# A change to a kernel

A Trainium2 kernel in raw Bass. Each change is traced through the code before it is run; then its result is given, and at the end why.

## The inputs

From the reference program:

~~~python
kernel_name = 'mk_seq_postln_d1_jaxref_r8_d94f27'
~~~

The reference program's inputs, by name, type and shape:

~~~text
L0_attn_hidden_states: float32 [1, 1024, 512]
L0_attn_in_proj_w: float32 [18560, 512]
L0_attn_conv_w: float32 [10240, 1, 4]
L0_attn_conv_b: float32 [10240]
L0_attn_dt_bias: float32 [128]
L0_attn_A_log: float32 [128]
L0_attn_D: float32 [128]
L0_attn_norm_w: float32 [8192]
L0_attn_out_proj_w: float32 [512, 8192]
L0_ffn_weight: float32 [512, 512]
L0_ffn_bias: float32 [512]
~~~

## The kernel

This version passes the check below. Parts that the changes do not touch are left out, as marked.

~~~python
from contextlib import ExitStack
import concourse.bass as bass
import concourse.mybir as mybir
import numpy as np
F32 = mybir.dt.float32
BF16 = mybir.dt.bfloat16
ALU = mybir.AluOpType
ACT = mybir.ActivationFunctionType
AX_X = mybir.AxisListType.X
P = 128
L, HID, NH, HD, G, NS, KC = 1024, 512, 128, 64, 8, 128, 4
DIN = NH * HD
NCH = L // P
KH = HID // P
UPG = DIN // G // P
HPG = NH // G
UNITS = G * UPG
# ... lines 18 to 38 left out
PROLOGUE_ITEMS = ["b", "c", "x", "cb", "bn"]
ITEMS_PER_GROUP = sum(len(bank_items(v, False, False)) for v in range(UPG))
BANK_BASE = (len(PROLOGUE_ITEMS) + sum(len(bank_items(v, True, False)) for v in range(UPG))
             - ITEMS_PER_GROUP)
EPILOGUE_ITEMS = ["a", "var"] + ["o"] * 4
def bank_count(g, v, item, first, last, nth=0):
    base = len(PROLOGUE_ITEMS) if first else ITEMS_PER_GROUP * g + BANK_BASE
    before = sum(len(bank_items(u, first, last)) for u in range(v))
    if v == UPG:
        return base + before + EPILOGUE_ITEMS.index(item) + nth + 1
    return base + before + bank_items(v, first, last).index(item) + 1
class Event:
    def __init__(self, sem, per=1, start=0):
        self.sem, self.per, self.start = sem, per, start
    def at(self, n, i=None):
        i = self.per if i is None else i + 1
        return self.per * (n - self.start) + i
def build(nc, a):
    with ExitStack() as ctx:
# ... lines 58 to 61 left out
        def sem(name):
            return ctx.enter_context(nc.semaphore(name))
# ... lines 64 to 68 left out
        raw = sb("raw", [P, 2 * HID])
        rawo = sb("rawo", [P, HID])
        ws = sb("ws", [P, 2, 2, 2, HID], BF16)
        wo = sb("wo", [P, 2, UPG, HID], BF16)
        ys = sb("ys", [P, 2, UPG, L], BF16)
        bcraw = sb("bcraw", [P, HID])
        par = sb("par", [P, 4, 8])
        bcpar = sb("bcpar", [P, 2, 5])
        xpad = sb("xpad", [P, PAD + L])
        xT = sb("xT", [P, 2, L])
# ... lines 79 to 88 left out
        xsf = sb("xsf", [P, L])
        xdf = sb("xdf", [P, L])
        xs = sb("xs", [P, 2, NCH, P], BF16)
        xd = sb("xd", [P, 2, NCH, P], BF16)
        st = sb("st", [P, NCH, P])
        sts = sb("sts", [P, 2, NCH, P], BF16)
        eb = sb("eb", [P, L])
        yt = sb("yt", [P, L])
        ssq = sb("ssq", [P, L])
        csg = sb("csg", [SELK, L], BF16)
        hp = sb("hp", [P, 4, NCH, HPG])
# ... lines 100 to 103 left out
        ones = sb("ones", [P, 1])
        eps = sb("eps", [P, 1])
        sd = sb("sd", [P, NCH])
        rstd = sb("rstd", [P, NCH])
        small = sb("small", [P, 16])
        pa = [psum("pa0", 512), psum("pa1", 512)]
        pb = psum("pb", L)
        pc = [psum("pc0", 512), psum("pc1", 512)]
        pd = psum("pd", L)
        bank_full = [sem("bank0_full"), sem("bank1_full")]
# ... lines 114 to 120 stand in the diff
        bcw_hi, bcw_split = sem("bcw_hi"), sem("bcw_split")
        conv = event("conv", 3, -1)
        x_ready = event("x_ready", 1, -1)
        bc_conv, bc_silu = sem("bc_conv"), sem("bc_silu")
        bc_hi, bc_lo = sem("bc_hi"), sem("bc_lo")
        ct_ready = sem("ct_ready")
        xtr = event("xtr")
        xs_f, xd_f = event("xs_f"), event("xd_f")
        xs_hi, xs_lo = event("xs_hi"), event("xs_lo")
        xd_hi, xd_lo = event("xd_hi"), event("xd_lo")
        pc_full = event("pc_full", 6)
        relu = event("relu", 4)
        expd = event("expd", 4)
        ebd = event("ebd", 2)
        glm, gl_hi, gl_lo = event("glm", 4), event("gl_hi", 4), event("gl_lo", 4)
        states = event("states")
        scan = event("scan", NCH - 1)
        st_hi, st_lo = event("st_hi"), event("st_lo")
        ydiag = event("ydiag", 4)
        yoff = event("yoff")
        y_off, y_diag, y_sum, y_gate = (event("y_off"), event("y_diag"), event("y_sum"),
# ... lines 142 to 152 left out
        hp_dram, cs_dram = a["hp_dram"], a["cs_dram"]
# ... lines 154 to 165 left out
        T = [acc[:].rearrange("p c n -> p (c n)")[:, i * L:(i + 1) * L] for i in range(4)]
# ... lines 167 to 193 left out
        def _(sp):
            def before():
                for dst, src in ((identf[:], a["identf"]), (identb[:], a["identb"]),
                                 (tri[:], a["tri"]), (e127, a["e127"]), (sel[:], a["sel"]),
                                 (raw[:, 0:HID], a["dt_w"]),
                                 (dtb, a["dt_bias"].unsqueeze(0).broadcast_to([P, NH])),
                                 (alog, a["A_log"].unsqueeze(0).broadcast_to([P, NH]))):
                    sp.dma_start(dst, src).then_inc(cin, 16)
                sp.dma_start(stage.rearrange("p (k t) -> p k t", k=KH),
                             a["hT"].rearrange("(k p) t -> p k t", p=P)).then_inc(cin2, 16)
                load_bc(0, 0)
            def load_bc(g, i):
                if not (isinstance(g, int) and g == 0 and i == 0):
                    sp.wait_ge(bcw_split, 2 * g + i)
                sp.dma_start(bcraw[:], bc_w[2 * g + i]).then_inc(bcraw_in, 16)
                if i == 0:
                    if not (isinstance(g, int) and g == 0):
                        sp.wait_ge(bc_conv, 6 * g)
                    sp.dma_start(bcpar[:], bc_pars[g]).then_inc(bcpar_in, 16)
            def load_group(g, first=False):
# ... lines 214 to 224 stand in the diff
                    sp.wait_ge(s_dve, 2)
                    for k in range(3):
                        if k:
                            sp.wait_ge(wsplit.sem, k)
                        sp.dma_start(raw[:], w_sets[k]).then_inc(raw_in, 16)
                        if k < 2:
                            sp.dma_start(par[:, k], pars[k]).then_inc(par_in, 16)
                        if k == 1:
                            load_bc(0, 1)
                    sp.wait_ge(s_dve, SETUP_DVE_HP)
                    sp.wait_ge(s_act, 10)
                    sp.dma_start(hp_dram.rearrange("g p k c h -> p g (k c h)"),
                                 hpx.rearrange("p g k c h -> p g (k c h)")).then_inc(s_hp, 16)
                    for i in range(SPLITS):
                        sp.dma_start(cs_dram[:, i * HPG:(i + 1) * HPG, :],
# ... lines 240 to 244 left out
                if v in (0, 3) and not last:
                    load_bc(g + 1, (0, 3).index(v))
                if not (last and v == UPG - 1):
                    sp.wait_ge(wsplit.sem, wsplit.at(n + 1))
                    sp.dma_start(raw[:], w_sets[n + 3]).then_inc(raw_in, 16)
                if not (first and v == 0):
                    sp.wait_ge(wo_lo.sem, wo_lo.at(n - 1))
                sp.dma_start(rawo[:], wo_w[n]).then_inc(rawo_in, 16)
                if not (last and v >= UPG - 2):
                    sp.dma_start(par[:, (v + 2) % 4], pars[n + 2]).then_inc(par_in, 16)
            def after():
                sp.wait_ge(bank_full[1], bank_count(G - 1, UPG - 1, "z", False, True))
                sp.dma_start(hid, a["hidden"].rearrange("(c p) n -> p c n", p=P)).then_inc(f_in, 16)
                sp.dma_start(fw, a["ffn_w"].rearrange("(c p) n -> p c n", p=P)).then_inc(f_in, 16)
                sp.dma_start(fbias, a["ffn_bias"].unsqueeze(0).broadcast_to([P, HID])).then_inc(f_in, 16)
                for c in range(NCH):
                    sp.wait_ge(fo_ready, c + 1)
                    sp.dma_start(a["out"][c * P:(c + 1) * P, :], acc[:, c]).then_inc(f_out, 16)
                sp.wait_ge(f_out, 16 * NCH)
            walk(sp, step, before, after)
        @block.tensor
        def _(pe):
# ... lines 267 to 302 left out
            def cb_items(g, count_cb, count_bn):
                pe.wait_ge(bc_lo, 2 * g + 2)
                pe.wait_ge(bc_hi, 2 * g + 2)
                for b in range(2):
# ... lines 307 to 311 left out
                    last.then_inc(bank_full[b], 1)
                for b in range(2):
# ... lines 314 to 317 left out
                    last.then_inc(bank_full[b], 1)
            def step(g, v, prologue=False, first=False, last=False):
                n = UPG * g + v
                if prologue:
                    for i, item in enumerate("bc"):
                        pe.wait_ge(bcw_split, i + 1)
                        for b in range(2):
                            project(bank(b, i + 1), bcw[:, 0], bcw[:, 1], b).then_inc(bank_full[b], 1)
                    pe.wait_ge(wsplit.sem, wsplit.at(-1))
                    for b in range(2):
                        project(bank(b, 3), ws[:, 1, 0, 0], ws[:, 1, 1, 0], b).then_inc(bank_full[b], 1)
                    cb_items(0, 4, 5)
                    return
                def count(item):
                    return bank_count(g, v, item, first, last)
                w = ws[:, v % 2]
                def broadcast(i):
                    b, half = i % 2, i % 2
                    if v == 0 and i == 0:
                        pe.wait_ge(csg_in, 16 * (g + 1))
                    if i >= 2:
                        pe.wait_ge(relu.sem, relu.at(n, i - 2))
                    elif not (first and v == 0):
                        pe.wait_ge(ebd.sem, ebd.at(n - 1, i))
                    h = 2 * v + (i // 2)
                    if i < 4:
                        which = sel[:, h, 0:1].broadcast_to([SELK, P])
                    else:
                        which = sel[:, 2 * v:2 * v + 2].rearrange("k h d -> k (h d)")
                    pe.matmul(pc[b][:], which, csg[:, half * HALF:(half + 1) * HALF],
                              start=True, stop=True).then_inc(pc_full.sem, 1)
                def diagonal(i):
                    head, half = i // 2, i % 2
                    pe.wait_ge(gl_lo.sem, gl_lo.at(n, i))
                    if i == 0:
                        pe.wait_ge(xs_lo.sem, xs_lo.at(n))
                        pe.wait_ge(xs_hi.sem, xs_hi.at(n))
                        if not (first and v == 0):
                            pe.wait_ge(y_diag.sem, y_diag.at(n - 1))
                    r = slice(head * HD, (head + 1) * HD)
                    for c in range(4):
                        k, t = 4 * half + c, slice(c * P, (c + 1) * P)
                        m = three(pd[r, k * P:(k + 1) * P], xs[:, 0, k, r], xs[:, 1, k, r],
                                  gl[:, i, 0, t], gl[:, i, 1, t], True, True)
                    m.then_inc(ydiag.sem, 1)
                def out_tile(b):
                    if b == 0 and v in (1, 5):
                        pe.wait_ge(y_hi.sem, y_hi.at(n - 2))
                        pe.wait_ge(y_lo.sem, y_lo.at(n - 2))
                        pe.wait_ge(wo_lo.sem, wo_lo.at(n - 2))
                    if v in range(1, 5):
                        out_half(bank(b, count("o")), 2 * (v - 1) + b, 4).then_inc(bank_full[b], 1)
                    else:
                        out_half(bank(b, count("a")), 2 * ((v - 5) % UPG) + b,
# ... lines 372 to 389 stand in the diff
                for c in range(NCH):
# ... lines 391 to 399 stand in the diff
                for c in range(NCH - 1):
# ... lines 401 to 407 stand in the diff
                    diagonal(i)
                if v in (2, 4) and not last:
                    i = (2, 4).index(v)
                    pe.wait_ge(bcw_split, 2 * (g + 1) + i + 1)
                    for b in range(2):
                        project(bank(b, count("bc")), bcw[:, 0], bcw[:, 1], b).then_inc(bank_full[b], 1)
# ... lines 414 to 417 left out
            def out_half(out, tile, u0):
                t = slice(tile * P, (tile + 1) * P)
                for u in range(u0, u0 + 4):
                    m = three(out, ys[:, 0, u, t], ys[:, 1, u, t], wo[:, 0, u], wo[:, 1, u],
                              u == u0, u == u0 + 3)
                return m
            def y_from_state(g, v, m):
                pe.wait_ge(st_lo.sem, st_lo.at(m))
                pe.wait_ge(st_hi.sem, st_hi.at(m))
                if v == 1:
                    pe.wait_ge(ct_ready, g + 1)
                for c in range(1, NCH):
                    t = slice(c * P, (c + 1) * P)
                    k = three(pb[:, t], sts[:, 0, c], sts[:, 1, c], cT[:, 0, t], cT[:, 1, t],
                              True, True)
                k.then_inc(yoff.sem, 1)
            def variance(g, count):
                n = UPG * g
                pe.wait_ge(y_ssq.sem, y_ssq.at(n - 1))
                for b in range(2):
# ... lines 438 to 441 left out
                    m.then_inc(bank_full[b], 1)
            def after():
                n = UNITS
                def count(item, nth=0):
                    return bank_count(G - 1, UPG, item, False, True, nth)
                y_from_state(G, 0, n - 1)
                for b in range(2):
                    out_half(bank(b, count("a")), NCH - 2 + b, 0).then_inc(bank_full[b], 1)
# ... lines 450 to 452 left out
                pe.wait_ge(wo_lo.sem, wo_lo.at(n - 1))
                for tile in range(NCH):
                    b = tile % 2
                    out_half(bank(b, count("o", tile // 2)), tile, 4).then_inc(bank_full[b], 1)
# ... lines 457 to 479 left out
        def _(act):
            A = act.activation
            def before():
# ... lines 483 to 485 left out
                A(ws[:, 0, 0, 0], raw[:, 0:HID], ACT.Copy).then_inc(s_act, 1)
# ... lines 487 to 492 left out
                A(csp[:, 0], pb[:], ACT.Copy).then_inc(s_act, 1)
# ... lines 494 to 500 left out
            def set_hi(k, parity):
                act.wait_ge(raw_in, 16 * (k + 1))
                A(ws[:, parity, 0], raw[:].rearrange("p (a n) -> p a n", a=2),
                  ACT.Copy).then_inc(w_hi, 1)
# ... lines 505 to 507 left out
            def bc_conv_in(b, i, count, g):
                act.wait_ge(bank_full[b], count)
# ... lines 510 to 512 left out
            def bc_take(g, i, count, n, first):
                if n is not None:
                    act.wait_ge(conv.sem, conv.at(n))
# ... lines 516 to 525 left out
            def x_take(k, vk, count, b):
                if b == 0:
                    act.wait_ge(par_in, 16 * (k + 1))
                act.wait_ge(bank_full[b], count)
                A(xpad[:, PAD + b * HALF:PAD + (b + 1) * HALF], pa[b][:], ACT.Copy)
                A(xT[:, vk % 2, b * HALF:(b + 1) * HALF], pa[b][:], ACT.Identity,
                  bias=par[:, vk % 4, KC:KC + 1],
                  scale=par[:, vk % 4, KC - 1:KC]).then_inc(bank_free[b], 1)
            def wo_high(m, vm):
                act.wait_ge(rawo_in, 16 * (m + 1))
                A(wo[:, 0, vm], rawo[:], ACT.Identity, scale=par[:, vm % 4, 6:7]).then_inc(wo_hi.sem, 1)
            def keep_half(b, tile, count):
                act.wait_ge(bank_full[b], count)
                A(accg[:, tile], pa[b][:], ACT.Copy).then_inc(bank_free[b], 1)
            def bn_take(count):
                for b in range(2):
                    act.wait_ge(bank_full[b], count)
                    A(bnat[:, b].rearrange("p c n -> p (c n)"), pa[b][:].bitcast(BF16),
                      ACT.Copy).then_inc(bank_free[b], 1)
            def gate_parts(m, vm):
                act.wait_ge(y_gate.sem, y_gate.at(m))
                A(ys[:, 0, vm], yt[:], ACT.Copy).then_inc(y_hi.sem, 1)
                A(eb[:], yt[:], ACT.Square).then_inc(y_sq.sem, 1)
            def spread(g, count):
                for b in range(2):
                    act.wait_ge(bank_full[b], count)
                    A(sd[:, 4 * b:4 * b + 4], pa[b][:, 0:4], ACT.Sqrt, bias=eps[:],
                      scale=1.0 / (DIN // G)).then_inc(bank_free[b], 1)
            def step(g, v, prologue=False, first=False, last=False):
                n = UPG * g + v
                if prologue:
# ... lines 557 to 559 left out
                    act.wait_ge(bank_full[1], 1)
# ... lines 561 to 568 left out
                    act.wait_ge(conv.sem, conv.at(-1))
                    A(xT[:, 0], xT[:, 0], ACT.Silu).then_inc(x_ready.sem, 1)
                    bn_take(5)
                    return
                def count(item):
                    return bank_count(g, v, item, first, last)
                def decay(i):
                    b, head, half = i % 2, i // 2, i % 2
                    act.wait_ge(pc_full.sem, pc_full.at(n, i))
                    if i >= 2:
                        act.wait_ge(gl_lo.sem, gl_lo.at(n, i - 2))
                    elif not (first and v == 0):
                        act.wait_ge(gl_lo.sem, gl_lo.at(n - 1, i + 2))
                    for c in range(4):
                        m = A(ex[:, b, c * P:(c + 1) * P], pc[b][:, c * P:(c + 1) * P], ACT.Relu,
                              bias=hp[:, 2, 4 * half + c, 2 * v + head:2 * v + head + 1], scale=-1.0)
                    m.then_inc(relu.sem, 1)
                    act.wait_ge(relu.sem, relu.at(n, i))
                    A(ex[:, b], ex[:, b], ACT.Exp, scale=-1.0).then_inc(expd.sem, 1)
                def matrix_hi(i):
                    act.wait_ge(glm.sem, glm.at(n, i))
                    if not (first and v == 0):
                        act.wait_ge(ydiag.sem, ydiag.at(n - 1, i))
                    A(gl[:, i, 0], ex[:, i % 2], ACT.Copy).then_inc(gl_hi.sem, 1)
                x_next = not (last and v == UPG - 1)
                keep = v >= 5 or (v == 0 and not first)
                keep_tile = 2 * ((v - 5) % UPG)
# ... lines 596 to 626 stand in the diff
                    keep_half(1, keep_tile + 1, count("a"))
# ... lines 628 to 633 stand in the diff
                    act.wait_ge(conv.sem, conv.at(n))
                    A(xT[:, (v + 1) % 2], xT[:, (v + 1) % 2], ACT.Silu).then_inc(x_ready.sem, 1)
                if not (first and v == 0):
                    act.wait_ge(y_ssq.sem, y_ssq.at(n - 1))
                for b in range(2):
                    act.wait_ge(pc_full.sem, pc_full.at(n, 4 + b))
                    A(eb[:, b * HALF:(b + 1) * HALF], pc[b][:], ACT.Exp).then_inc(ebd.sem, 1)
                act.wait_ge(scan.sem, scan.at(n))
                if not (first and v == 0):
                    act.wait_ge(yoff.sem, yoff.at(n - 1))
                A(sts[:, 0, 1:].rearrange("p c n -> p (c n)"),
                  st[:, 1:].rearrange("p c n -> p (c n)"), ACT.Copy).then_inc(st_hi.sem, 1)
                if v in (2, 4) and not last:
                    bc_take(g + 1, (2, 4).index(v), count("bc"), n, False)
                if v == 0 and not first:
                    spread(g, count("var"))
                if v == UPG - 1 and not last:
                    bn_take(count("bn"))
            def after():
# ... lines 653 to 660 stand in the diff
                spread(G, count("var"))
                for c in range(2 * NCH):
                    act.wait_ge(f_var, c + 1)
                    A(small[:, 15:16], small[:, 7:8], ACT.Sqrt, bias=eps[:]).then_inc(f_sd, 1)
            walk(act, step, before, after)
        @block.vector
        def _(dve):
# ... lines 668 to 672 left out
            def before():
                dve.wait_ge(s_act, 1)
                dve.tensor_tensor(hs[:, 1].rearrange("p k t -> p (k t)"), stage,
                                  hs[:, 0].rearrange("p k t -> p (k t)"), ALU.subtract).then_inc(s_dve, 1)
                dve.wait_ge(s_act, 2)
                made[0] = 1
                chain(dve.tensor_tensor(ws[:, 0, 1, 0], raw[:, 0:HID], ws[:, 0, 0, 0], ALU.subtract))
                dve.wait_ge(s_pe, 1)
                chain(dve.tensor_tensor(chunks(T[0]), chunks(pb[:]), over_chunks(dtb), ALU.add))
# ... lines 682 to 690 left out
                chain(dve.scalar_tensor_tensor(T[1], T[1], 1.0, T[2], ALU.add, ALU.mult))
                chain(dve.tensor_scalar(T[0], T[0], 0.0, None, ALU.max))
                chain(dve.scalar_tensor_tensor(T[0], T[1], 2.0, T[0], ALU.mult, ALU.add))
                chain(dve.scalar_tensor_tensor(chunks(T[1]), chunks(T[0]), -1.0, over_chunks(alog),
                                               ALU.mult, ALU.mult))
# ... lines 696 to 702 left out
                chain(dve.tensor_tensor(T[3], pd[:], T[2], ALU.subtract))
                assert made[0] == SETUP_DVE_DIFF
                chain(dve.tensor_tensor(res1, pb[:], csp[:, 0], ALU.subtract))
                assert made[0] == SETUP_DVE_R1
                dve.wait_ge(s_act, 9)
                chain(dve.tensor_tensor(res2, res1, csp[:, 1], ALU.subtract))
                assert made[0] == SETUP_DVE_R2
                chain(dve.tensor_copy(by_group(0), chunk_group_head(T[0])))
                chain(dve.tensor_tensor(by_group(1), chunk_group_head(T[0]), chunk_group_head(T[3]),
# ... lines 712 to 728 stand in the diff
                conv_taps(bcT[:], bcpar[:, i], bc_conv, 3 * (2 * g + i))
            def cb_take(g, count):
                for b in range(2):
                    dve.wait_ge(bank_full[b], count)
                    m = dve.tensor_tensor(cbm[:, 4 * b:4 * b + 4],
                                          pa[b][:].rearrange("p (c n) -> p c n", c=4),
                                          tri[:].unsqueeze(1).broadcast_to([P, 4, P]), ALU.mult)
                    m.then_inc(bank_free[b], 1)
            def ct_take(g):
                dve.wait_ge(bc_lo, 2 * g + 2)
                dve.wait_ge(bc_hi, 2 * g + 2)
                dve.tensor_copy(cT[:].rearrange("p s t -> p (s t)"),
                                cnext[:].rearrange("p s t -> p (s t)")).then_inc(ct_ready, 1)
            def gate_diag(m, vm):
                if not (isinstance(m, int) and m == 0):
                    dve.wait_ge(y_sq.sem, y_sq.at(m - 1))
                    dve.wait_ge(y_lo.sem, y_lo.at(m - 1))
# ... lines 746 to 766 stand in the diff
                dve.tensor_tensor(yt[:], yt[:], zT[:], ALU.mult).then_inc(y_gate.sem, 1)
            def add_out(tile, b, count):
                dve.wait_ge(bank_full[b], count)
                dve.tensor_tensor(accg[:, tile], accg[:, tile], pa[b][:], ALU.add).then_inc(bank_free[b], 1)
                dve.wait_ge(bank_free[b], count)
                dve.scalar_tensor_tensor(acc[:, tile], accg[:, tile], rstd[:, tile:tile + 1],
                                         acc[:, tile], ALU.mult, ALU.add).then_inc(acc_sum, 1)
# ... lines 774 to 778 left out
            def step(g, v, prologue=False, first=False, last=False):
                n = UPG * g + v
                if prologue:
                    bc_conv_of(0, 0, 1)
                    bc_conv_of(0, 1, 2)
                    x_conv(-1, -1, 3)
                    cb_take(0, 4)
                    ct_take(0)
                    return
                def count(item):
                    return bank_count(g, v, item, first, last)
                x_next = not (last and v == UPG - 1)
                started = not (first and v == 0)
                add = v in range(1, 5) and not first
                def times(kind, dst, ev, used):
                    if started:
                        dve.wait_ge(used.sem, used.at(n - 1))
                    dve.tensor_tensor(dst[:].rearrange("p (c h d) -> p c h d", c=NCH, h=2),
                                      pb[:].rearrange("p (c h d) -> p c h d", c=NCH, h=2),
                                      hp[:, kind, :, 2 * v:2 * v + 2].unsqueeze(3)
                                      .broadcast_to([P, NCH, 2, HD]), ALU.mult).then_inc(ev.sem, 1)
                def times_hi(part, src, ready, hi, used):
                    dve.wait_ge(ready.sem, ready.at(n))
                    if started:
                        dve.wait_ge(used.sem, used.at(n - 1))
                    dve.tensor_copy(part[:, 0].rearrange("p c n -> p (c n)"), src[:]).then_inc(hi.sem, 1)
                def matrix(i):
                    dve.wait_ge(expd.sem, expd.at(n, i))
                    dve.tensor_tensor(ex[:, i % 2], ex[:, i % 2],
                                      cbm[:, 4 * (i % 2):4 * (i % 2) + 4].rearrange("p c n -> p (c n)"),
                                      ALU.mult).then_inc(glm.sem, 1)
                def matrix_lo(i):
                    dve.wait_ge(gl_hi.sem, gl_hi.at(n, i))
                    dve.tensor_tensor(gl[:, i, 1], ex[:, i % 2], gl[:, i, 0],
# ... lines 813 to 858 stand in the diff
                        m = dve.scalar_tensor_tensor(
# ... lines 860 to 865 stand in the diff
                    cb_take(g + 1, count("cb"))
            def after():
                n = UNITS
# ... lines 869 to 875 stand in the diff
                made[0] = 0
                def link(m):
                    chain(m, f_chain)
                A, B, C, D = xsf[:, 0:HID], xsf[:, HID:], xdf[:, 0:HID], xdf[:, HID:]
                X1, Y = yt[:, 0:HID], yt[:, HID:]
                def quantise(out, sem_out):
# ... lines 882 to 884 left out
                    link(dve.tensor_tensor(D, C, B, ALU.subtract))
                    dve.tensor_tensor(C, A, C, ALU.subtract)
                    dve.tensor_scalar(B, B, tie, m[0], ALU.subtract, ALU.add)
                    link(dve.tensor_scalar(D, D, tie, m[1], ALU.subtract, ALU.add))
                    dve.tensor_scalar(C, C, tie, m[2], ALU.subtract, ALU.add)
                    link(dve.tensor_scalar(D, D, m[1], None, ALU.subtract))
                    link(dve.scalar_tensor_tensor(B, B, m[0], D, ALU.subtract, ALU.add))
                    dve.scalar_tensor_tensor(out, C, m[2], B, ALU.subtract, ALU.add).then_inc(*sem_out)
                dve.wait_ge(f_in, 48)
                for o in range(4):
# ... lines 895 to 904 left out
                    dve.tensor_tensor(w, b3, scale.unsqueeze(2).broadcast_to([P, 4, P]),
                                      ALU.mult).then_inc(fw_quant, 1)
                    dve.wait_ge(fw_quant, o + 1)
                for k in range(KH):
                    dve.wait_ge(fw_tr, k + 1)
                    src = pc[k % 2][:]
# ... lines 911 to 926 left out
                for c in range(NCH):
                    if c == 0:
                        dve.wait_ge(acc_sum, NCH * G)
                    else:
                        dve.wait_ge(fo_ready, c)
                    link(dve.tensor_tensor(Y, hid[:, c], acc[:, c], ALU.add))
# ... lines 933 to 935 left out
                    link(dve.tensor_scalar(scale, amax, 3.0, 1.0 / 6.0, ALU.min, ALU.mult))
                    dve.reciprocal(inv, scale)
                    link(dve.tensor_scalar(A, X1, -3.0, 3.0, ALU.max, ALU.min))
                    link(dve.tensor_scalar(A, A, inv, None, ALU.mult))
                    quantise(fq, (fq_ready, 1))
                    link(dve.tensor_tensor(Y, X1, fbias, ALU.add))
                    dve.wait_ge(fq_tr, c + 1)
                    dve.tensor_copy(fqt.rearrange("p k t -> p (k t)"),
                                    pb[:, 0:256].bitcast(BF16)).then_inc(fqt_ready, 1)
                    dve.wait_ge(f_mm, c + 1)
                    link(dve.scalar_tensor_tensor(Y, pd[:, 0:HID], scale, Y, ALU.mult, ALU.add))
                    norm(acc[:, c], Y, 2 * c + 1, fo_ready)
            walk(dve, step, before, after)
        @block.gpsimd
        def _(pool):
            def before():
# ... lines 952 to 960 stand in the diff
                pool.wait_ge(bcw_hi, 2 * g + i + 1)
                pool.tensor_tensor(bcw[:, 1], bcraw[:], bcw[:, 0], ALU.subtract).then_inc(bcw_split, 1)
            def bc_low(g, i):
# ... lines 964 to 969 stand in the diff
            def gate_sum(m, vm):
                pool.wait_ge(y_sq.sem, y_sq.at(m))
                if vm == 0:
                    pool.tensor_tensor(ssq[:], eb[:], ones[:].broadcast_to([P, L]),
                                       ALU.mult).then_inc(y_ssq.sem, 1)
                else:
                    pool.wait_ge(y_ssq.sem, y_ssq.at(m - 1))
                    pool.tensor_tensor(ssq[:], ssq[:], eb[:], ALU.add).then_inc(y_ssq.sem, 1)
            def step(g, v, prologue=False, first=False, last=False):
# ... lines 979 to 1009 stand in the diff
def kernel(L0_attn_hidden_states, L0_attn_in_proj_w, L0_attn_conv_w, L0_attn_conv_b, L0_attn_dt_bias,
           L0_attn_A_log, L0_attn_D, L0_attn_norm_w, L0_attn_out_proj_w, L0_ffn_weight, L0_ffn_bias):
    import concourse.bacc as bacc
    from concourse.bass_utils import run_bass_kernel_spmd
    import ml_dtypes
# ... lines 1015 to 1017 left out
    tiles = w.reshape(-1, P, KH, P).transpose(0, 3, 2, 1).reshape(-1, P, HID)
    z_t, x_t, b_t, c_t = 0, UNITS, 2 * UNITS, 2 * UNITS + G
    wo = np.ascontiguousarray(np.asarray(L0_attn_out_proj_w).T).reshape(UNITS, P, HID)
    sets = np.zeros((UNITS + 2, P, 2, HID), f32)
    sets[:UNITS, :, 0] = tiles[x_t:x_t + UNITS]
    sets[1:UNITS + 1, :, 1] = tiles[z_t:z_t + UNITS]
    bc_w = np.stack([tiles[b_t:b_t + G], tiles[c_t:c_t + G]], axis=1).reshape(2 * G, P, HID)
    taps = np.concatenate([np.asarray(L0_attn_conv_w)[:, 0, :],
                           np.asarray(L0_attn_conv_b)[:, None]], axis=1).reshape(-1, P, KC + 1)
    pars = np.zeros((UNITS, P, 8), f32)
    pars[:, :, 0:KC + 1] = taps[:UNITS]
    pars[:, :, 5] = np.repeat(np.asarray(L0_attn_D), HD).reshape(UNITS, P)
    pars[:, :, 6] = np.asarray(L0_attn_norm_w).reshape(UNITS, P)
# ... lines 1031 to 1045 left out
    aps = {k: nc.dram_tensor("in_" + k, x.shape, mybir.dt.from_np(x.dtype), kind="ExternalInput").ap()
           for k, x in ins.items()}
    aps["out"] = nc.dram_tensor("out", (L, HID), F32, kind="ExternalOutput").ap()
    aps["hp_dram"] = nc.dram_tensor("hp_dram", (G, P, 4, NCH, HPG), F32, kind="Internal").ap()
    aps["cs_dram"] = nc.dram_tensor("cs_dram", (G, SELK, L), BF16, kind="Internal").ap()
# ... lines 1051 to 1053 left out
~~~

## The check

Each version is built for the chip and then run in the instruction-level simulator with its race detector on. The run must end, and the outputs must be finite and agree with the reference within bounds. A version can fail by a data race, a semaphore race, a deadlock, NaN or inf, wrong values, a read of memory that it has not written, or a refusal by the build. The simulator fills memory that was never written with NaN and refuses most reads of bytes that still belong to an earlier tile.

## Change 1, to the kernel above

~~~diff
--- before.py
+++ after.py
@@ -114,7 +114,7 @@
         bank_free = [sem("bank0_free"), sem("bank1_free")]
         raw_in, rawo_in, par_in = sem("raw_in"), sem("rawo_in"), sem("par_in")
         bcraw_in, bcpar_in = sem("bcraw_in"), sem("bcpar_in")
-        csg_in, hp_in = sem("csg_in"), sem("hp_in")
+        csg_in, hp_in, hpc_in = sem("csg_in"), sem("hp_in"), sem("hpc_in")
         w_hi = sem("w_hi")
         wsplit = event("wsplit", 1, -1)
         wo_hi, wo_lo = event("wo_hi"), event("wo_lo")
@@ -214,11 +214,14 @@
                 if first:
                     sp.wait_ge(s_hp, 16 * 4)
                 else:
-                    n = UPG * g - 1
-                    sp.wait_ge(pc_full.sem, pc_full.at(n))
-                    sp.wait_ge(scan.sem, scan.at(n))
+                    sp.wait_ge(pc_full.sem, pc_full.at(UPG * g - 1))
                 sp.dma_start(csg[:], cs_dram[g]).then_inc(csg_in, 16)
-                sp.dma_start(hp[:], hp_dram[g]).then_inc(hp_in, 16)
+                if not first:
+                    sp.wait_ge(gl_lo.sem, gl_lo.at(UPG * g - 1))
+                sp.dma_start(hp[:, 0:3], hp_dram[g, :, 0:3]).then_inc(hp_in, 16)
+                if not first:
+                    sp.wait_ge(scan.sem, scan.at(UPG * g - 1))
+                sp.dma_start(hp[:, 3], hp_dram[g, :, 3]).then_inc(hpc_in, 16)
             def step(g, v, prologue=False, first=False, last=False):
                 n = UPG * g + v
                 if prologue:
@@ -372,18 +375,19 @@
                                  0).then_inc(bank_full[b], 1)
                 def project_z(b):
                     project(bank(b, count("z")), w[:, 0, 1], w[:, 1, 1], b).then_inc(bank_full[b], 1)
-                broadcast(0)
-                broadcast(1)
+                early = v in (0, 1, 3, 5)
+                if early:
+                    broadcast(0)
+                    broadcast(1)
                 pe.wait_ge(wsplit.sem, wsplit.at(n))
                 for b in range(2):
                     if not (last and v == UPG - 1):
                         project(bank(b, count("x")), w[:, 0, 0], w[:, 1, 0], b).then_inc(bank_full[b], 1)
-                    broadcast(2 + b)
-                if not (first and v == 0):
-                    y_from_state(g, v, n - 1)
-                out = v >= 5 or not first
-                if out:
-                    out_tile(0)
+                    if b or not early:
+                        broadcast(2 * b)
+                        broadcast(2 * b + 1)
+                    if b == 0 and not (first and v == 0):
+                        y_from_state(g, v, n - 1)
                 pe.wait_ge(x_ready.sem, x_ready.at(n - 1))
                 if not (first and v == 0):
                     pe.wait_ge(y_off.sem, y_off.at(n - 1))
@@ -391,9 +395,11 @@
                     m = pe.transpose(pb[:, c * P:(c + 1) * P], xT[:, v % 2, c * P:(c + 1) * P],
                                      identf[:])
                 m.then_inc(xtr.sem, 1)
-                if out:
+                if v >= 5 or not first:
+                    out_tile(0)
                     out_tile(1)
                 project_z(0)
+                project_z(1)
                 pe.wait_ge(xs_f.sem, xs_f.at(n))
                 pe.wait_ge(xd_lo.sem, xd_lo.at(n))
                 pe.wait_ge(xd_hi.sem, xd_hi.at(n))
@@ -401,7 +407,6 @@
                     m = three(pb[:, c * P:(c + 1) * P], bnat[:, 0, c], bnat[:, 1, c],
                               xd[:, 0, c], xd[:, 1, c], True, True)
                 m.then_inc(states.sem, 1)
-                project_z(1)
                 broadcast(4)
                 broadcast(5)
                 for i in range(4):
@@ -596,31 +601,27 @@
                 if v == 0:
                     act.wait_ge(hp_in, 16 * (g + 1))
                 decay(0)
-                decay(1)
                 if x_next:
-                    set_hi(n + 2, (v + 1) % 2)
                     act.wait_ge(conv.sem, conv.at(n - 1))
                     if v in (3, 5) and not last:
                         act.wait_ge(bc_conv, 3 * (2 * (g + 1) + (3, 5).index(v) + 1))
                     if not (first and v == 0):
                         act.wait_ge(y_diag.sem, y_diag.at(n - 1))
                     x_take(n + 1, v + 1, count("x"), 0)
+                decay(1)
                 matrix_hi(0)
-                matrix_hi(1)
                 if x_next:
                     x_take(n + 1, v + 1, count("x"), 1)
-                if not (first and v == 0):
-                    act.wait_ge(ydiag.sem, ydiag.at(n - 1))
-                    wo_high(n - 1, (v - 1) % UPG)
+                matrix_hi(1)
                 if v in (2, 4) and not last:
                     act.wait_ge(ct_ready, g + 1)
                     bcw_take(g + 1, (2, 4).index(v))
-                decay(2)
+                if not (first and v == 0):
+                    gate_parts(n - 1, (v - 1) % UPG)
                 if keep:
                     keep_half(0, keep_tile, count("a"))
+                decay(2)
                 decay(3)
-                if not (first and v == 0):
-                    gate_parts(n - 1, (v - 1) % UPG)
                 matrix_hi(2)
                 matrix_hi(3)
                 if keep:
@@ -628,6 +629,7 @@
                 for b in range(2):
                     act.wait_ge(bank_full[b], count("z"))
                     A(zT[:, b * HALF:(b + 1) * HALF], pa[b][:], ACT.Silu).then_inc(bank_free[b], 1)
+                wo_high(n, v)
                 if v in (3, 5) and not last:
                     bc_finish(g + 1, (3, 5).index(v))
                 if x_next:
@@ -653,8 +655,6 @@
                 n = UNITS
                 def count(item, nth=0):
                     return bank_count(G - 1, UPG, item, False, True, nth)
-                act.wait_ge(ydiag.sem, ydiag.at(n - 1))
-                wo_high(n - 1, UPG - 1)
                 for b in range(2):
                     keep_half(b, NCH - 2 + b, count("a"))
                 gate_parts(n - 1, UPG - 1)
@@ -712,17 +712,20 @@
                                         ALU.mult))
                 chain(dve.tensor_copy(by_group(2), chunk_group_head(T[2])))
                 assert made[0] == SETUP_DVE_HP
-            def conv_taps(dst, taps, ev_sem, base):
+            def conv_taps(dst, taps, ev_sem, base, between=()):
                 for j in range(PAD):
                     i = PAD - 1 - j
                     dve.scalar_tensor_tensor(dst, xpad[:, i:i + L], taps[:, i:i + 1], dst, ALU.mult,
                                              ALU.add).then_inc(ev_sem, 1)
+                    if j < len(between):
+                        between[j]()
                     if j < PAD - 1:
                         dve.wait_ge(ev_sem, base + j + 1)
-            def x_conv(n, v, count):
+            def x_conv(n, v, count, between=()):
                 for b in range(2):
                     dve.wait_ge(bank_free[b], count)
-                conv_taps(xT[:, (v + 1) % 2], par[:, (v + 1) % 4], conv.sem, conv.at(n - 1))
+                conv_taps(xT[:, (v + 1) % 2], par[:, (v + 1) % 4], conv.sem, conv.at(n - 1),
+                          between)
             def bc_conv_of(g, i, count):
                 for b in range(2):
                     dve.wait_ge(bank_free[b], count)
@@ -746,21 +749,19 @@
                 dve.wait_ge(ydiag.sem, ydiag.at(m))
                 dve.scalar_tensor_tensor(yt[:], xT[:, vm % 2], par[:, vm % 4, 5:6], pd[:], ALU.mult,
                                          ALU.add).then_inc(y_diag.sem, 1)
+            def wo_low(m, vm):
+                dve.wait_ge(wo_hi.sem, wo_hi.at(m))
+                dve.scalar_tensor_tensor(wo[:, 1, vm], rawo[:], par[:, vm % 4, 6:7],
+                                         wo[:, 0, vm], ALU.mult, ALU.subtract).then_inc(wo_lo.sem, 1)
+            def decay_off(m):
+                dve.wait_ge(yoff.sem, yoff.at(m))
+                dve.wait_ge(ebd.sem, ebd.at(m))
+                dve.tensor_tensor(eb[:, P:], pb[:, P:], eb[:, P:], ALU.mult).then_inc(y_off.sem, 1)
             def state_lo(m):
                 dve.wait_ge(st_hi.sem, st_hi.at(m))
                 dve.tensor_tensor(sts[:, 1, 1:], st[:, 1:], sts[:, 0, 1:],
                                   ALU.subtract).then_inc(st_lo.sem, 1)
-            def wo_low(m, vm):
-                dve.wait_ge(wo_hi.sem, wo_hi.at(m))
-                dve.scalar_tensor_tensor(wo[:, 1, vm], rawo[:], par[:, vm % 4, 6:7],
-                                         wo[:, 0, vm], ALU.mult, ALU.subtract).then_inc(wo_lo.sem, 1)
-            def gate(m, vm, z_count):
-                dve.wait_ge(yoff.sem, yoff.at(m))
-                dve.wait_ge(ebd.sem, ebd.at(m))
-                dve.tensor_tensor(eb[:, P:], pb[:, P:], eb[:, P:], ALU.mult).then_inc(y_off.sem, 1)
-                dve.wait_ge(y_off.sem, y_off.at(m))
-                dve.wait_ge(y_diag.sem, y_diag.at(m))
-                dve.tensor_tensor(yt[:, P:], yt[:, P:], eb[:, P:], ALU.add).then_inc(y_sum.sem, 1)
+            def gate(m, z_count):
                 dve.wait_ge(y_sum.sem, y_sum.at(m))
                 for b in range(2):
                     dve.wait_ge(bank_free[b], z_count)
@@ -813,46 +814,45 @@
                                       ALU.subtract).then_inc(gl_lo.sem, 1)
                 if started:
                     gate_diag(n - 1, (v - 1) % UPG)
-                    state_lo(n - 1)
                 if v == 0:
                     for b in range(2):
                         dve.wait_ge(bank_free[b], len(PROLOGUE_ITEMS) - 1 if first else
                                     bank_count(g - 1, UPG - 1, "cb", False, False))
+                if started:
+                    state_lo(n - 1)
+                    wo_low(n - 1, (v - 1) % UPG)
+                if v in (3, 5) and not last:
+                    bc_conv_of(g + 1, (3, 5).index(v), bank_count(g, v - 1, "bc", first, last))
+                if started:
+                    decay_off(n - 1)
                 matrix(0)
                 matrix(1)
-                if v in (3, 5) and not last:
-                    bc_conv_of(g + 1, (3, 5).index(v), bank_count(g, v - 1, "bc", first, last))
                 matrix_lo(0)
-                matrix_lo(1)
                 if started:
-                    wo_low(n - 1, (v - 1) % UPG)
-                    gate(n - 1, (v - 1) % UPG,
-                         bank_count(g - 1, UPG - 1, "z", False, False) if v == 0 else
+                    gate(n - 1, bank_count(g - 1, UPG - 1, "z", False, False) if v == 0 else
                          bank_count(g, v - 1, "z", first, last))
-                if add:
-                    add_out(2 * (v - 1), 0, count("o"))
                 if v == 0:
                     dve.wait_ge(hp_in, 16 * (g + 1))
                 dve.wait_ge(xtr.sem, xtr.at(n))
                 times(1, xdf, xd_f, xd_lo)
+                times_hi(xd, xdf, xd_f, xd_hi, states)
+                matrix_lo(1)
+                if add:
+                    add_out(2 * (v - 1), 0, count("o"))
                 times(0, xsf, xs_f, xs_lo)
-                times_hi(xd, xdf, xd_f, xd_hi, states)
+                times_hi(xs, xsf, xs_f, xs_hi, ydiag)
                 matrix(2)
-                times_hi(xs, xsf, xs_f, xs_hi, ydiag)
                 matrix(3)
                 if add:
                     add_out(2 * (v - 1) + 1, 1, count("o"))
-                matrix_lo(2)
-                if x_next:
-                    x_conv(n, v, count("x"))
-                matrix_lo(3)
-                if v == 0 and started:
-                    ct_take(g)
-                dve.wait_ge(states.sem, states.at(n))
-                if started:
-                    dve.wait_ge(st_hi.sem, st_hi.at(n - 1))
-                dve.tensor_copy(st[:, 1], pb[:, 0:P]).then_inc(scan.sem, 1)
-                for c in range(1, NCH - 1):
+                def scan_start():
+                    if v == 0:
+                        dve.wait_ge(hpc_in, 16 * (g + 1))
+                    dve.wait_ge(states.sem, states.at(n))
+                    if started:
+                        dve.wait_ge(st_lo.sem, st_lo.at(n - 1))
+                    dve.tensor_copy(st[:, 1], pb[:, 0:P]).then_inc(scan.sem, 1)
+                def scan_next(c):
                     dve.wait_ge(scan.sem, scan.at(n, c - 1))
                     for h in range(2):
                         r = slice(h * HD, (h + 1) * HD)
@@ -860,6 +860,17 @@
                             st[:, c + 1, r], st[:, c, r], hp[:, 3, c, 2 * v + h:2 * v + h + 1],
                             pb[:, c * P + h * HD:c * P + (h + 1) * HD], ALU.mult, ALU.add)
                     m.then_inc(scan.sem, 1)
+                if x_next:
+                    x_conv(n, v, count("x"), (lambda: matrix_lo(2), lambda: matrix_lo(3),
+                                              scan_start))
+                else:
+                    matrix_lo(2)
+                    matrix_lo(3)
+                    scan_start()
+                if v == 0 and started:
+                    ct_take(g)
+                for c in range(1, NCH - 1):
+                    scan_next(c)
                 if v == 0 and not first:
                     rstd_take(g, count("var"))
                 if v == UPG - 1 and not last:
@@ -869,7 +880,8 @@
                 gate_diag(n - 1, UPG - 1)
                 state_lo(n - 1)
                 wo_low(n - 1, UPG - 1)
-                gate(n - 1, UPG - 1, bank_count(G - 1, UPG - 1, "z", False, True))
+                decay_off(n - 1)
+                gate(n - 1, bank_count(G - 1, UPG - 1, "z", False, True))
                 rstd_take(G, bank_count(G - 1, UPG, "var", False, True))
                 for tile in range(NCH):
                     add_out(tile, tile % 2, bank_count(G - 1, UPG, "o", False, True, tile // 2))
@@ -952,9 +964,13 @@
                 pool.memset(xpad[:, 0:PAD], 0.0).then_inc(s_pool, 1)
                 pool.memset(eps[:], EPS).then_inc(s_pool, 1)
                 pool.memset(ones[:], 1.0).then_inc(s_pool, 1)
-            def split_set(k, parity):
+            def split_set(k, parity, hi_too=True):
+                src = raw[:].rearrange("p (a n) -> p a n", a=2)
+                if hi_too:
+                    pool.wait_ge(raw_in, 16 * (k + 1))
+                    pool.tensor_tensor(ws[:, parity, 0], src, ones[:].unsqueeze(2)
+                                       .broadcast_to([P, 2, HID]), ALU.mult).then_inc(w_hi, 1)
                 pool.wait_ge(w_hi, k + 1)
-                src = raw[:].rearrange("p (a n) -> p a n", a=2)
                 pool.tensor_tensor(ws[:, parity, 1], src, ws[:, parity, 0],
                                    ALU.subtract).then_inc(wsplit.sem, 1)
             def split_bc(g, i):
@@ -964,6 +980,10 @@
                 pool.wait_ge(bc_hi, 2 * g + i + 1)
                 pool.tensor_tensor((bT, cnext)[i][:, 1], bcT[:], (bT, cnext)[i][:, 0],
                                    ALU.subtract).then_inc(bc_lo, 1)
+            def add_off(m):
+                pool.wait_ge(y_off.sem, y_off.at(m))
+                pool.wait_ge(y_diag.sem, y_diag.at(m))
+                pool.tensor_tensor(yt[:, P:], yt[:, P:], eb[:, P:], ALU.add).then_inc(y_sum.sem, 1)
             def gate_low(m, vm):
                 pool.wait_ge(y_hi.sem, y_hi.at(m))
                 pool.tensor_tensor(ys[:, 1, vm], yt[:], ys[:, 0, vm], ALU.subtract).then_inc(y_lo.sem, 1)
@@ -979,31 +999,36 @@
                 n = UPG * g + v
                 if prologue:
                     split_bc(0, 0)
-                    split_set(0, 1)
+                    split_set(0, 1, False)
                     split_bc(0, 1)
-                    split_set(1, 0)
+                    split_set(1, 0, False)
                     bc_low(0, 0)
                     bc_low(0, 1)
                     pool.wait_ge(s_dve, SETUP_DVE_HP)
                     pool.wait_ge(s_act, 10)
                     pool.memset(acc[:], 0.0).then_inc(s_pool, 1)
                     return
+                if not (first and v == 0):
+                    add_off(n - 1)
                 if not (last and v == UPG - 1):
+                    if first and v == 0:
+                        pool.wait_ge(bank_full[1], len(PROLOGUE_ITEMS))
                     split_set(n + 2, (v + 1) % 2)
                 if v in (2, 4) and not last:
                     split_bc(g + 1, (2, 4).index(v))
-                if not (first and v == 0):
-                    gate_low(n - 1, (v - 1) % UPG)
                 for part, f, hi, lo in ((xd, xdf, xd_hi, xd_lo), (xs, xsf, xs_hi, xs_lo)):
                     pool.wait_ge(hi.sem, hi.at(n))
                     pool.tensor_tensor(part[:, 1].rearrange("p c n -> p (c n)"), f[:],
                                        part[:, 0].rearrange("p c n -> p (c n)"),
                                        ALU.subtract).then_inc(lo.sem, 1)
+                    if f is xdf and not (first and v == 0):
+                        gate_low(n - 1, (v - 1) % UPG)
                 if not (first and v == 0):
                     gate_sum(n - 1, (v - 1) % UPG)
                 if v in (3, 5) and not last:
                     bc_low(g + 1, (3, 5).index(v))
             def after():
+                add_off(UNITS - 1)
                 gate_low(UNITS - 1, UPG - 1)
                 gate_sum(UNITS - 1, UPG - 1)
             walk(pool, step, before, after)
~~~

### Trace

1. The hunks in order.
   - A new semaphore `hpc_in`.
   - `load_group`: the `hp` load becomes kinds 0:3 (`hp_in`, after `gl_lo`) and kind 3 (`hpc_in`, after `scan`); `csg` waits on `pc_full` only.
   - PE step: broadcasts 0 and 1 are early for v in (0,1,3,5); `y_from_state` goes between the two x projections; both `out_tile` calls follow the transposes; `project_z(1)` goes before the states matmuls.
   - ACT step: `set_hi` is gone, `x_take` is interleaved with `decay`, `gate_parts` is earlier, and `wo_high(n, v)` follows the z reads. `after()` loses its `wo_high`.
   - DVE: `between` callbacks in `conv_taps`; `gate` is split into `decay_off` and `gate`; the order is changed; `scan_start` runs inside `x_conv`.
   - Pool: `split_set` also makes the hi part; new `add_off`; `gate_low` sits between the xd and xs parts.

2. Sizes: UPG = 8192/8/128 = 8, UNITS = 64. PAD must be 3, since conv has 3 increments per unit.

3. `hp` load for g=1 (n-1 = 7). Kinds 0 and 1 are read by `times` on DVE; `times_hi` waits `xd_f`/`xs_f`, so both reads are complete before `matrix_lo(3)` gives the last `gl_lo`. Kind 2 is the Relu bias in `decay`, and relu → expd → glm → gl_hi → gl_lo is a semaphore chain. Kind 3 is read only by `scan_next`, covered by `scan.at(7)`. Readers wait 16*(g+1): ACT and DVE on `hp_in`, `scan_start` on `hpc_in`. `hp[:, 3]` and `hp_dram[g, :, 3]` are both [P, 8, 16]. `csg` is read only by broadcasts, so `pc_full.at(7)` covers it.

4. Does Pool overwrite `ws` under PE? In step n it writes `ws[:, (v+1)%2]`, last read by PE's x and z projections of step n-1. `add_off(n-1)` first waits `y_diag.at(n-1)`, which follows all four `ydiag` of n-1, issued after z; the Trainium skill says matmuls complete in program order. In step 0 Pool waits `bank_full[1]` at 5, after the prologue's x projection (3). Its inputs are `raw`, under `raw_in` 16*(n+3), and `ones`, broadcast [P,1] → [P,2,512]. `ones` comes from Pool's own memset in `before()`, and Pool's wait for `bank_full[1]` at 5 stands between that and this first read. The lo part waits `w_hi` at k+1, so the new hi → lo read has a semaphore. ACT gives `w_hi` 1 and 2; Pool's 3 needs `raw_in` 48, which SP issues after `wsplit` 2, so the increments are ordered.

5. SP against Pool. SP step n waits `wsplit.at(n+1)` = n+3, given by `split_set(n+2)` in Pool step n, whose raw set was loaded in SP step n-1. No cycle.

6. `wo_high(n, v)`. `rawo` n is loaded in SP step n after `wo_lo.at(n-1)`, and `wo_low(n-1)` runs early in DVE step n, needing `wo_hi(n-1)` from ACT step n-1. For unit 63 the load is unconditional, so the removed `after()` call is replaced. Does it overwrite `wo` under PE? Units 0..3 are read by "a" tiles at v=5,6,7 and the next v=0; unit 0 is rewritten at v=0, after ACT waits for z in both banks, and z follows both `out_tile` calls. Units 4..7 are read at v=1..4; unit 4 is rewritten at v=4 after that step's z. Closed. At v=5 and v=1, PE waits y_hi, y_lo and wo_lo of n-2, the last unit it reads. The `par` slot of unit n is replaced in SP step n+2, after `wo_lo.at(n+1)`.

7. PE broadcasts. Early steps issue 0,1 first, and at b=1 they issue 2,3. Other steps issue 0,1 at b=0 and 2,3 at b=1. All six occur once, in order, so `pc_full` counts stay right. Each waits for the relu or ebd that emptied its bank, except broadcasts 0 and 1 of the first step.

8. `pb` over a step. `y_from_state(n-1)` waits `st_lo.at(n-1)`, after the scan's reads. `decay_off` reads pb after `yoff`; transposes wait `y_off.at(n-1)`. States wait `xs_f`, after both `times` reads. The next use waits the scan again. No bank is shared by two engines at once. `st` is rewritten after `st_lo(n-1)`, `sts` after `yoff(n-1)`.

9. Does `project_z(1)` before states make a cycle? Bank 1 must be emptied of the out tile. For v=0 or v≥5 that is `keep_half(1)` on ACT, after `matrix_hi(3)`, needing glm(3), so DVE `matrix(3)`; for v=1..4 it is `add_out(.., 1)`, after `matrix(3)`. Everything before these on DVE needs yoff(n-1), y_sum(n-1), xtr(n), and `states.at(n-1)`: nothing from states(n). `scan_start`, which does need states(n), comes later, and `keep_half(1)` does not await it. With no out tile (first group, v<5) z needs only `x_take`.

10. The ACT/DVE pair in a middle step, n=11 (v=3). ACT: decay(0), then `x_take(0)` waits conv, bc_conv and y_diag(10). DVE gives y_diag, st_lo, wo_lo and then bc_conv before any matrix, and bc_conv needs only `bc_take` from ACT's step 10. `decay_off` needs PE's `y_from_state`, after x(0); x(0) needs only wsplit and the bank freed in step 10. Then decay(1) lets matrix(1) run, and matrix_hi(0) lets matrix_lo(0) run. `gate` needs `y_sum` from Pool's first instruction of the step; ACT's `gate_parts` needs `y_gate`. decay(2) needs gl_lo(0), decay(3) needs gl_lo(1), which DVE gives after xtr, and PE reaches the transposes with only relu(0) and relu(1). Pool's `gate_low` before xs delays xs_lo, needed by diagonals, and what follows it on Pool, but not xd_lo. No cycle.

11. `between`: the taps give conv 3n+4, 3n+5, 3n+6, with `matrix_lo(2)` and `matrix_lo(3)` between them and `scan_start` after the last, each using its own semaphore. gl_hi(2) and gl_hi(3) do not depend on this conv. On the last unit the else branch runs all three.

12. `yt` and `eb`. gate_diag writes yt after y_sq and y_lo of n-2. `add_off` waits y_off and y_diag; `gate` waits y_sum; Square overwrites eb after y_gate. The new Exp waits `y_ssq.at(n-1)`. zT is rewritten after `gate_parts` has waited y_gate. `ct_take` at v=0 follows `decay_off`'s yoff wait, so PE has finished with the old cT.

13. The tail. DVE runs decay_off, then gate, and Pool `after()` has `add_off(63)`. SP's `after()` loads `hid`, `fw` and `fbias` once `bank_full[1]` reaches the last z, which now precedes the last states matmuls. What these alias is left out. Buffers read only by projections would be free by then; one read by states would not. This stays open.

14. Weighing. No printed line gives a race, cycle or wrong count. The riskiest new access is Pool's write of `ws` hi while PE projects, closed by `pool.wait_ge(y_diag.sem, y_diag.at(m))`. The residual risk is the unseen aliasing in step 13. The forecast is a pass.

Verdict before the run: it passes the check (chance of passing: 86 in 100).

### Result

The version failed with a semaphore race.

~~~text
SemaphoreRace: SP (I-95) increments semaphore 106:par_in from 48 to 64 and is not ordered after Activation (I-6280)'s wait for it >= 48, which can be met by SP (I-90) (incremented it to 48) and also by this update: on hardware the wait may pass after either.
~~~

## Trying a fix

The message names two SP loads of par: I-90 brings par_in to 48, I-95 to 64. After the two setup loads, SP step n brings it to 16*(n+3), so these are steps 0 and 1. The ACT wait for 48 is `x_take(n + 1, ...)` in step 1. Before the change SP's `wo_lo.at(n - 1)` implied `wo_high(n - 1)` in ACT step n, after that wait. The move to `wo_high(n, v)` puts `wo_hi` in ACT step n-1, so `wo_lo` no longer covers it. `wsplit.at(n + 1)` does not either: Pool now makes its set alone. SP therefore has to order each increment after the ACT wait or after the increments it counts. A wait on `par_in` at 16*(n+2) supplies the second and leaves `wo_high` moved. The printed `raw_in`, `rawo_in`, `hp_in` and `hpc_in` waits keep their consumers ahead of the next load.

~~~diff
--- before.py
+++ after.py
@@ -255,4 +255,5 @@
                 sp.dma_start(rawo[:], wo_w[n]).then_inc(rawo_in, 16)
                 if not (last and v >= UPG - 2):
+                    sp.wait_ge(par_in, 16 * (n + 2))
                     sp.dma_start(par[:, (v + 2) % 4], pars[n + 2]).then_inc(par_in, 16)
             def after():
~~~

Before SP step n, exactly n+2 loads of `par` have been issued, so the wait asks for their full count and cannot block forever. Every later increment then follows all the increments that ACT's wait counts, in every step and also in step 0. No count or buffer changes. The remaining risk is a second fault hidden so far, chiefly what `hid`, `fw` and `fbias` alias in the tail, which no printed line shows. A pass is likelier than not. Chance of passing: 77 in 100.

The patched version passed the check.

The run confirms that the wait on `par_in` removes the report and that no second fault, the tail's aliasing included, shows in the check; the patched version was not run on a chip. The patch cures the fault: each `par` load in a step is issued only after the one before it has landed. It gives up the overlap of two such loads and holds SP's later loads behind that wait. The rest of the change stays.

## Why change 1 failed

For a wait for at least a count that the waiting engine does not already know to be met, an increment that could meet it in place of a counted one must be ordered after the wait or after the increments that it counted. Before the change `wo_lo` gave the first order in step 1; the patch gives the second.

A chip could be harmed (not run). The Trainium skill's DMA page says that with two DMAs in flight on one semaphore, the later one's early engine completions can fill the count before the earlier has landed. ACT could then read stale `par`.

The trace in hindsight. Step 6 stopped short. It followed `wo_high(n, v)` for the bytes of `wo`, `rawo` and the `par` slot, and closed with the slot being replaced "after `wo_lo.at(n+1)`". That data argument holds, but `wo_lo` had a second duty: it told SP that ACT had passed its `par_in` wait before the next `par_in` increment. No step checked that.

Step 5 tested SP against Pool only for a cycle, and step 4 checked the order of increments on `w_hi` but not on `par_in`.

The printed code was enough to see the risk. Lines 240 to 244, which come before these waits in SP's code, are left out; the report shows that they give neither order. Tracing back SP's two waits before the load in step 1, `wo_lo.at(0)` to `wo_high` in ACT step 0 and `wsplit` 4 to Pool's `add_off(0)`, shows that neither needs `x_take` in ACT step 1. Neither waits for the `par` load of step 0 to land, so neither order was there. Step 14's claim that no printed line gives a race was therefore false.

To carry over. When a change moves an instruction whose increment another queue waits on before a DMA, check whether that wait also kept the DMA's increment of a shared semaphore behind an earlier threshold wait, or else whether the increments which that wait counts come first. Clearing the buffer of overwrite hazards does not settle this.
